# A change to a kernel

A Trainium2 kernel in raw Bass. Each change is traced through the code before it is run; then its result is given, and at the end why.

## The inputs

From the reference program:

~~~python
kernel_name = 'mk_prb_d2_jaxref_r8_79e052'
~~~

The reference program's inputs, by name, type and shape:

~~~text
L0_attn_x: float32 [2, 1024, 256]
L0_attn_A_log: float32 [256, 16]
L0_attn_D_param: float32 [256]
L0_attn_x_proj_w: float32 [160, 256]
L0_attn_dt_proj_w: float32 [256, 128]
L0_attn_dt_proj_b: float32 [256]
L0_ffn_router_w: float32 [8, 256]
L0_ffn_gate_w: float32 [8, 176, 256]
L0_ffn_up_w: float32 [8, 176, 256]
L0_ffn_down_w: float32 [8, 256, 176]
L1_attn_wq_sem: float32 [256, 1024]
L1_attn_wk_sem: float32 [256, 1024]
L1_attn_wq_geo: float32 [256, 1024]
L1_attn_wk_geo: float32 [256, 1024]
L1_attn_wv: float32 [256, 2048]
L1_attn_wo: float32 [2048, 256]
L1_attn_gate_logit: float32 [16]
L1_ffn_gate_w: float32 [60, 256]
L1_ffn_shared_gate_w: float32 [1, 256]
L1_ffn_w13: float32 [60, 352, 256]
L1_ffn_w2: float32 [60, 256, 176]
L1_ffn_se_gate_up_w: float32 [1408, 256]
L1_ffn_se_down_w: float32 [256, 704]
~~~

## The kernel

This version passes the check below. Parts that the changes do not touch are left out, as marked.

~~~python
from contextlib import ExitStack
import numpy as np
import concourse.bass as bass
from concourse import mybir
F32 = mybir.dt.float32
F32R = mybir.dt.float32r
BF16 = mybir.dt.bfloat16
I32 = mybir.dt.int32
U32 = mybir.dt.uint32
ALU = mybir.AluOpType
ACT = mybir.ActivationFunctionType
AX = mybir.AxisListType
P = 128
BATCH, SEQ, D = 2, 1024, 256
T = BATCH * SEQ
NT = T // P
DC = D // P
NG = 4
GT = NT // NG
EPS = 1e-5
STATES, RANK = 16, 128
XD = RANK + 2 * STATES
INNER = 176
IC = INNER // 2
E0, E1 = 8, 60
K1 = 4
SHARED = 4
# ... lines 28 to 30 left out
RING = 4
GU_BANK, DN_BANK = (5, 3), (7, 2)
HEADS, QK = 16, 64
class Route:
    def __init__(self, tiles_n, slots, result, etab_dram, w13_dram, w2_dram, routed, n_weights):
        self.tiles_n, self.routed, self.n_weights = tiles_n, routed, n_weights
# ... lines 37 to 43 left out
def build(nc, x_in, a_log, d_param, xproj, dtproj, dt_bias, router0, w13_0, w2_0,
          router1, w13_1, w2_1, wqkv, wo_h, gate_logit, rope, out, only0=False):
    ctx = ExitStack()
    with ctx:
        def sb(name, shape, dt=F32):
            return ctx.enter_context(nc.sbuf_tensor(name, shape, dt))
        def sem(name):
            return ctx.enter_context(nc.semaphore(name))
        def dram(name, shape, dt=F32):
            return nc.dram_tensor(name, shape, dt).ap()
        ps = ctx.enter_context(nc.psum_tensor("ps", [P, 8, 512], F32))
        bc_rows = dram("bc_rows", [2 * STATES, T])
        sorted1 = dram("sorted1", [TILES1 * P, D])
        result1 = dram("result1", [TILES1 * P, D])
        etab1 = dram("etab1", [P, 1], I32)
        sorted0 = dram("sorted0", [TILES0 * P, D])
        result0 = dram("result0", [TILES0 * P, D])
        etab0 = dram("etab0", [P, 1], I32)
        xr = sb("xr", [P, NT, D])
        xn = sb("xn", [P, NT, D])
        ident = sb("ident", [P, P])
        ident_b = sb("ident_b", [P, P], BF16)
        before = sb("before", [P, P], BF16)
# ... lines 67 to 73 left out
        def sb0(name, shape, dt=F32):
            return base0.enter_context(nc.sbuf_tensor(name, shape, dt))
        zeros = sb0("zeros", [P, 2048])
        xnT = sb0("xnT", [P, DC, T])
        delta = sb0("delta", [P, DC, T])
        dx = sb0("dx", [P, DC, T])
        xpw = sb0("xpw", [P, DC, XD])
        dtw = sb0("dtw", [P, D])
        dtb = sb0("dtb", [P, DC])
        alog = sb0("alog", [P, DC, STATES])
        aneg = sb0("aneg", [P, DC, STATES])
        dpar = sb0("dpar", [P, DC])
        rw0 = sb0("rw0", [P, DC, E0])
        decay = sb0("decay", [P, 2, DC, SEQ])
        state = sb0("state", [P, 2, DC, SEQ])
        brow = sb0("brow", [P, 2, SEQ])
        crow = sb0("crow", [P, 2, SEQ])
        sq = state[:, 0].rearrange("p c t -> p (c t)")
        sp_x = decay[:, 0].rearrange("p c t -> p (c t)")
        sp_e = decay[:, 1].rearrange("p c t -> p (c t)")
        sp_s = state[:, 0].rearrange("p c t -> p (c t)")
        sp_z = state[:, 1].rearrange("p c t -> p (c t)")
        dtT = brow[:, :, :].rearrange("p a t -> p (a t)")
        bcT = crow[0:2 * STATES, :, :].rearrange("p a t -> p (a t)")
        def ring_buffers(r, n, alloc):
            r.w13 = alloc(f'w13r{n}', [P, RING, DC, 2 * INNER])
            r.w2 = alloc(f'w2r{n}', [IC, RING, 2, D])
            r.xs = alloc(f'xs{n}', [P, RING, D])
            r.xt = alloc(f'xt{n}', [P, 2, D])
            r.th = alloc(f'th{n}', [P, 2, INNER])
            r.ga = alloc(f'ga{n}', [P, 2, INNER])
            r.hh = alloc(f'hh{n}', [P, 2, INNER])
            r.ht = alloc(f'ht{n}', [IC, 2, 2, P])
            r.yy = alloc(f'yy{n}', [P, RING, D])
            r.got = alloc(f'got{n}', [P, 4, D])
        def route_buffers(r, n, e, k, alloc, el, keep_alloc):
            r.E = e
            r.K = k
# ... lines 112 to 125 left out
            r.tiles = alloc(f'tiles{n}', [P, e])
# ... lines 127 to 132 left out
            r.ecoli = keep_alloc(f'ecoli{n}', [P, 1], I32)
            r.ecmp = alloc(f'ecmp{n}', [P, e])
            r.logits_ready = sem(f'logits_ready{n}')
            r.step = sem(f'route_step{n}')
            r.ranks_ready = sem(f'ranks_ready{n}')
            r.m_ready = sem(f'm_ready{n}')
            r.slots_ready = sem(f'slots_ready{n}')
            r.scattered = sem(f'scattered{n}')
            r.tiles_known = sem(f'tiles_known{n}')
            r.table_stored = sem(f'table_stored{n}')
            r.table_loaded = sem(f'table_loaded{n}')
            r.zeroed = sem(f'zeroed{n}')
            r.etab = keep_alloc(f'etabrow{n}', [1, 192], I32)
            r.x_loaded = [sem(f'tokens_loaded{n}_{q}') for q in range(RING)]
            r.w13_loaded = [sem(f'w13_loaded{n}_{q}') for q in range(RING)]
            r.w2_loaded = [sem(f'w2_loaded{n}_{q}') for q in range(RING)]
            r.shared_added = sem(f'shared_added{n}')
            r.xt_ready = sem(f'xt_ready{n}')
            r.xt_copied = sem(f'xt_copied{n}')
            r.gu_ready = sem(f'gu_ready{n}')
            r.tanh_ready = sem(f'tanh_ready{n}')
            r.act_step = sem(f'gated{n}')
            r.h_done = sem(f'h_done{n}')
            r.ht_ready = sem(f'ht_ready{n}')
            r.ht_copied = sem(f'ht_copied{n}')
            r.dn_done = sem(f'dn_done{n}')
            r.y_copied = sem(f'y_copied{n}')
            r.stored = [sem(f'y_stored{n}_{q}') for q in range(RING)]
            r.gathered = [sem(f'gathered{n}_{q}') for q in range(4)]
# ... lines 162 to 168 stand in the diff
        ctx1 = ExitStack()
        xnr = sbk("xnr", [P, DC, T], F32R)
        xnl = sbk("xnl", [P, DC, T], F32R)
        xnT1 = sbk("xnT1", [P, DC, T])
        gsc = sbk("gsc", [P, 2, HEADS])
        rowsum = sbk("rowsum", [P, 2, 8])
        rinv = sbk("rinv", [P, 2, 8])
        negmax = sbk("negmax", [P, 2, 8])
        rw1 = sbk("rw1", [P, DC, E1 + 1])
        keep1 = {}
        def alloc_keep1(name, shape, dt=F32):
            return sbk(name, shape, dt)
        kslot = alloc_keep1
        att = ExitStack()
        def sba(name, shape, dt=F32):
            return att.enter_context(nc.sbuf_tensor(name, shape, dt))
        slot_w = kslot("slot1", [P, K1, NT], U32)
        weight_w = kslot("weight1", [P, NT, 8])
        ecoli_w = kslot("ecoli1", [P, 1], I32)
        etab_w = kslot("etabrow1", [1, 192], I32)
        kept = {"slot1": slot_w, "weight1": weight_w, "ecoli1": ecoli_w, "etabrow1": etab_w}
        wraw = sba("wraw", [P, 3, DC, P])
        wr = sba("wr", [P, 2, DC, P], F32R)
        wl = sba("wl", [P, 2, DC, P], F32R)
        wv = sba("wv", [P, DC, P])
        woraw = sba("woraw", [P, D])
        wo = sba("wo", [P, D])
        rope_t = sba("rope_t", [P, 2, SEQ])
        qkr = sba("qkr", [P, 2, 2, SEQ], F32R)
        qkl = sba("qkl", [P, 2, 2, SEQ], F32R)
# ... lines 199 to 203 left out
        staged = sba("staged", [P, D])
# ... lines 205 to 207 left out
        def sbo(name, shape, dt=F32):
            return over.enter_context(nc.sbuf_tensor(name, shape, dt))
        pb = sbo("pb", [P, 2, SEQ])
# ... lines 211 to 213 left out
        R1 = Route(ALL1, sorted1, result1, etab1, w13_1, w2_1, TILES1, E1 + SHARED)
        route_buffers(R1, 1, E1, K1, lambda n, sh, dt=F32: over2.enter_context(nc.sbuf_tensor(n, sh, dt)), E1 + 1,
# ... lines 216 to 219 left out
        ring_buffers(R1, 1, lambda n, sh, dt=F32: over3.enter_context(nc.sbuf_tensor(n, sh, dt)))
        over3.close()
        ctx1.close()
        s_x = [sem(f"x_loaded{g}") for g in range(NG)]
# ... lines 224 to 245 left out
        s_hc = sem("hc_ready")
        s_ysum = sem("y_summed")
# ... lines 248 to 290 left out
        def route_dve(v, r):
# ... lines 292 to 307 left out
            for k in range(r.K):
# ... lines 309 to 311 left out
            if r.K == 1:
                step(v.tensor_copy(r.m[:], r.hot[:, 0]))
            else:
                step(v.tensor_tensor(r.m[:], r.hot[:, 0], r.hot[:, 1], ALU.add))
                for k in range(2, r.K):
# ... lines 317 to 325 left out
            step(v.tensor_copy(r.tiles[:], r.cnti[:]))
            step(v.tensor_tensor_scan(r.upto[:], r.ecmp[:], r.tiles[:], 0.0, ALU.mult, ALU.add))
            step(v.tensor_tensor(r.base[:], r.upto[:], r.tiles[:], ALU.subtract))
# ... lines 329 to 335 left out
            for k in range(r.K):
# ... lines 337 to 354 left out
        def route_pool(g, r):
            g.wait_ge(r.zeroed, 16 * r.zero_dmas)
            g.wait_ge(r.slots_ready, 1)
            for k in range(r.K):
# ... lines 359 to 361 left out
        def route_sp(sp, r):
# ... lines 363 to 365 left out
            sp.dma_start(r.etab[0:1, 0:r.routed], r.etab_dram[0:r.routed, :].rearrange("p o -> o p")).then_inc(r.table_loaded, 16)
            sp.wait_ge(r.table_loaded, 16)
            sp.wait_ge(r.scattered, 16 * NT * r.K)
        def zero_fill(sp, r):
            rows = 1024
            total = r.routed * P
            r.zero_dmas = -(-total // rows)
            for q in range(r.zero_dmas):
                n = min(rows, total - q * rows)
                sp.dma_start(r.slots[q * rows:q * rows + n, :].rearrange("(p a) d -> p (a d)", p=P),
                             zeros[:, 0:n * D // P]).then_inc(r.zeroed, 16)
        def tile_steps(eng, r, fn):
            first_shared, end = r.routed // RING, r.tiles_n // RING
            def out(i):
                for q in range(RING):
                    def kind(a, s=i * RING + q):
                        return None if s < a or s - a >= r.tiles_n else 'routed' if s - a < r.routed else 'shared'
                    fn(i, q, kind)
            def loop(lo, hi, what):
                with eng.Fori(lo, hi) as i:
                    for q in range(RING):
# ... lines 387 to 389 left out
            loop(2, first_shared, 'routed')
# ... lines 391 to 396 left out
        def experts_sp(sp, r):
            def fn(i, q, kind):
                s = i * RING + q
                if kind(0):
                    if kind(0) == 'routed':
                        e = sp.value_load(r.etab[0:1, bass.ds(s, 1)], min_val=0, max_val=r.n_weights - 1)
                    w(sp, r.gu_ready, s - 3)
                    if kind(0) == 'routed':
                        sp.dma_start(r.xs[:, q], r.slots[bass.ds(s * P, P), :]).then_inc(r.x_loaded[q], 16)
                        sp.dma_start(r.w13[:, q], r.w13_dram[bass.ds(e, 1)].rearrange("o p c n -> (o p) c n")).then_inc(r.w13_loaded[q], 16)
                    else:
                        token_tile = i - r.routed // RING
                        sp.dma_start(r.xs[:, q], xn[:, bass.ds(token_tile, 1), :].rearrange("p o d -> p (o d)")).then_inc(r.x_loaded[q], 16)
                        if isinstance(i, int) and s < r.routed + SHARED:
                            sp.dma_start(r.w13[:, q], r.w13_dram[r.E + q]).then_inc(r.w13_loaded[q], 16)
            tile_steps(sp, r, fn)
        def experts_pool(g, r):
            def load(i, q):
                s = i * RING + q
# ... lines 416 to 419 left out
            for q in range(RING):
                load(0, q)
            with g.Fori(1, r.routed // RING) as i:
                for q in range(RING):
                    load(i, q)
            if r.tiles_n > r.routed:
                for q in range(SHARED):
                    g.wait_ge(r.dn_done, r.routed + q - 3)
                    g.dma_start(r.w2[:, q], r.w2_dram[r.E + q]).then_inc(r.w2_loaded[q], 16)
        def experts_pe(pe, r):
            uses = r.routed // RING
            def fn(i, q, kind):
                s = i * RING + q
                if kind(0):
                    pe.wait_ge(r.x_loaded[q], (i + 1) * 16)
                    w(pe, r.xt_copied, s)
                    for c in range(DC):
                        last = pe.transpose(ps[:, 4, c * P:(c + 1) * P], r.xs[:, q, c * P:(c + 1) * P], ident[:])
                    last.then_inc(r.xt_ready, 1)
                if kind(1):
                    b = (q - 1) % RING
                    turn = i + (q - 1) // RING
                    if kind(1) == 'routed' or isinstance(i, int) and turn == uses:
# ... lines 443 to 445 left out
                    for c in range(DC):
                        last = pe.matmul(ps[:, GU_BANK[b % 2], 0:2 * INNER], r.xt[:, b % 2, c * P:(c + 1) * P], r.w13[:, b, c],
                                         start=c == 0, stop=c == DC - 1)
                    last.then_inc(r.gu_ready, 1)
                if kind(2):
                    b = (q - 2) % RING
                    pe.wait_ge(r.h_done, s - 1)
                    w(pe, r.ht_copied, s - 2)
                    for c in range(2):
                        last = pe.transpose(ps[0:IC, 6, c * P:(c + 1) * P], r.hh[:, b % 2, c * IC:(c + 1) * IC], ident[:])
                    last.then_inc(r.ht_ready, 1)
                if kind(3):
                    b = (q - 3) % RING
                    turn = i + (q - 3) // RING
                    pe.wait_ge(r.ht_copied, s - 2)
                    if kind(3) == 'routed':
# ... lines 462 to 464 left out
                    else:
                        if isinstance(i, int) and turn == uses:
                            pe.wait_ge(r.w2_loaded[b], (turn + 1) * 16)
                        if b == 0:
                            if isinstance(i, int) and turn == uses:
                                pe.wait_ge(r.y_copied, r.routed)
# ... lines 471 to 473 left out
                    for c in range(2):
                        last = pe.matmul(ps[:, bank, 0:D], r.ht[:, b % 2, c], r.w2[:, b, c],
# ... lines 476 to 478 left out
        def experts_act(act, r):
            def fn(i, q, kind):
                s = i * RING + q
                if kind(0):
                    act.wait_ge(r.xt_ready, s + 1)
                    w(act, r.gu_ready, s - 1)
                    act.copy(r.xt[:, q % 2], ps[:, 4, 0:D]).then_inc(r.xt_copied, 1)
                if kind(1):
# ... lines 487 to 489 left out
                    act.activation(r.th[:, b], ps[:, GU_BANK[b], 0:INNER], ACT.Tanh, scale=0.5).then_inc(r.tanh_ready, 1)
                if kind(3) == 'routed':
                    b = (q - 3) % RING
                    act.wait_ge(r.dn_done, s - 2)
                    w(act, r.stored[b], (i + (q - 3) // RING) * 16)
                    act.copy(r.yy[:, b], ps[:, DN_BANK[b % 2], 0:D]).then_inc(r.y_copied, 1)
                if kind(4) == 'routed':
                    b = (q - 4) % RING
                    act.wait_ge(r.y_copied, s - 3)
                    act.dma_start(r.result[bass.ds((s - 4) * P, P), :], r.yy[:, b]).then_inc(r.stored[b], 16)
            tile_steps(act, r, fn)
        def experts_dve(v, r):
            def add_result(i, k):
                n = i * r.K + k
                v.wait_ge(r.gathered[k], 16 * (i + 1))
                w(v, r.added, n)
                if k == 0:
                    v.wait_ge(r.shared_added, i + 1)
                xi = xr[:, bass.ds(i, 1), :].rearrange("p o d -> p (o d)")
                v.scalar_tensor_tensor(xi, r.got[:, k, :], r.weight[:, bass.ds(i, 1), k], xi, ALU.mult, ALU.add).then_inc(r.added, 1)
            def fn(i, q, kind):
                s = i * RING + q
                if kind(1):
                    b = (q - 1) % 2
                    v.wait_ge(r.tanh_ready, s)
                    v.scalar_tensor_tensor(r.ga[:, b], r.th[:, b], 1.0, ps[:, GU_BANK[b], 0:INNER], ALU.add, ALU.mult).then_inc(r.act_step, 1)
                    v.wait_ge(r.act_step, s)
                    w(v, r.ht_ready, s - 2)
                    v.scalar_tensor_tensor(r.hh[:, b], r.ga[:, b], 0.5, ps[:, GU_BANK[b], INNER:2 * INNER], ALU.mult, ALU.mult).then_inc(r.h_done, 1)
                if kind(2):
                    b = (q - 2) % 2
                    v.wait_ge(r.ht_ready, s - 1)
                    w(v, r.dn_done, s - 3)
                    v.tensor_copy(r.ht[:, b].rearrange("p c t -> p (c t)"), ps[0:IC, 6, 0:2 * P]).then_inc(r.ht_copied, 1)
                if kind(3) == 'shared' and q == 2:
                    token_tile = i - 1 - r.routed // RING
                    v.wait_ge(r.dn_done, s - 2)
                    xi = xr[:, bass.ds(token_tile, 1), :].rearrange("p o d -> p (o d)")
                    v.scalar_tensor_tensor(xi, ps[:, DN_BANK[0], 0:D], r.weight[:, bass.ds(token_tile, 1), r.K], xi,
                                           ALU.mult, ALU.add).then_inc(r.shared_added, 1)
                if r.tiles_n > r.routed and (not isinstance(i, int) and kind(0) == 'shared' or isinstance(i, int) and i >= r.tiles_n // RING):
                    add_result(i - 2 - r.routed // RING, q)
            tile_steps(v, r, fn)
        def gather_pool(g, r):
            for q in range(RING):
                g.wait_ge(r.stored[q], 16 * r.routed // RING)
            n = 0
            for i in range(NT):
                for k in range(r.K):
                    if n >= 4:
                        g.wait_ge(r.added, n - 3)
# ... lines 541 to 556 stand in the diff
        def chunks(qt):
            return [(chunk_of(qt) + j // 4, j, min(j + 4, qt + 1)) for j in range(0, qt + 1, 4)]
        CHUNKS = 12
        def use7(it, n):
            return 5 + 5 * it + n + 1
        OUT1, W2, W3, OUT0, W0, W1, VHALF = range(7)
        def use6(it, n):
            return 7 * it + n - 1 if not (isinstance(it, int) and it == ITS) else 7 * it + n - 2
        def heads_loop(eng, body):
            for b in range(BATCH):
                body(0, b, False)
            with eng.Fori(1, HEADS - 1) as h:
                for b in range(BATCH):
                    body(h, b, False)
            for b in range(BATCH):
                body(HEADS - 1, b, b == BATCH - 1)
        def first(it):
            return isinstance(it, int) and it == 0
        def three(pe, out_ap, a_r, a_l, b_r, b_l, start, stop):
            pe.matmul(out_ap, a_r, b_r, start=start, stop=False)
            pe.matmul(out_ap, a_l, b_r, start=False, stop=False)
            return pe.matmul(out_ap, a_r, b_l, start=False, stop=stop)
        def att_pe(pe):
            def scores(it, qt, buf):
                w(pe, s_exp, 8 * it + qt - 1)
                if qt == 4:
                    w(pe, s_ql, 4 * it + 4)
                if qt == 8:
                    w(pe, s_ql, 4 * it + 6)
                qn = qt % 8
# ... lines 587 to 597 left out
            def piece(p, target_b, count):
                w(pe, s_e7, count - 1)
                which, half = p % 2, p // 2
                sl = slice(target_b * SEQ + half * 512, target_b * SEQ + half * 512 + 512)
# ... lines 602 to 604 left out
            def v_half(half, bank, target_b, s_fill):
                for i in range(4):
                    t0 = target_b * SEQ + (half * 4 + i) * P
# ... lines 608 to 610 left out
            def transposes(it, qt):
                w(pe, s_exp, 8 * it + qt + 1)
                for ci, j0, j1 in chunks(qt):
# ... lines 614 to 623 left out
                    for j in range(j0, j1):
                        last = pe.transpose(ps[:, 4 + ci % 2, (j - j0) * P:(j - j0 + 1) * P], pb[:, qt % 2, j * P:(j + 1) * P], ident[:])
# ... lines 626 to 632 left out
            def project_out(which, count):
                w(pe, s_e6, count - 1)
                for a in range(2):
                    sl = slice((2 * (which % 2) + a) * P, (2 * (which % 2) + a + 1) * P)
                    last = pe.matmul(ps[:, 6, a * D:(a + 1) * D], ot[:, sl], wo[:], start=True, stop=True)
# ... lines 638 to 644 left out
            pe.wait_ge(s_split, 2 * NG)
# ... lines 646 to 655 left out
            def body(h, b, last):
                it = 2 * h + b
                for qt in range(8):
# ... lines 659 to 665 left out
                    if qt in (2, 3, 5, 6) and not last:
                        if qt == 2 and b == BATCH - 1:
# ... lines 668 to 750 left out
        def att_dve(dve):
# ... lines 752 to 775 left out
            def add_out(which, b_out, count):
                dve.wait_ge(s_b6, count)
                for a in range(2):
                    qn = 2 * which + a
                    i = b_out * 8 + qn
                    last = dve.scalar_tensor_tensor(xr[:, i, :], ps[:, 6, a * D:(a + 1) * D], rinv[:, b_out, qn:qn + 1], xr[:, i, :], ALU.mult, ALU.add)
# ... lines 782 to 842 left out
        def att_pool(g):
# ... lines 844 to 853 left out
            def body(h, b, last):
# ... lines 855 to 857 left out
                g.tensor_copy(slot_cols[:].unsqueeze(2), R1.slot[:, 2 * b:2 * b + 2, bass.ds(h, 1)]).then_inc(s_cols, 1)
# ... lines 859 to 863 left out
                for k in range(2):
                    g.indirect_dma_start(R1.slots, bass.IndirectOffsetOnAxis(ap=slot_cols[:, k:k + 1], axis=0),
                                         staged[:], None).then_inc(R1.scattered, 16)
                g.wait_ge(R1.scattered, 32 * it + 32)
# ... lines 868 to 876 left out
                sp.wait_ge(s_ws, h)
                sp.dma_start(wraw[:], wqkv[bass.ds(h, 1)].rearrange("o p a c n -> (o p) a c n")).then_inc(s_wraw, 16)
                sp.wait_ge(s_wos, h)
                sp.dma_start(woraw[:], wo_h[bass.ds(h, 1)].rearrange("o p n -> (o p) n")).then_inc(s_wor, 16)
        block = ctx.enter_context(nc.Block())
        @block.sync
        def _(sp):
            for g in range(NG):
                sp.dma_start(xr[:, g * GT:(g + 1) * GT, :],
                             x_in[g * GT * P:(g + 1) * GT * P, :].rearrange("(i p) d -> p i d", p=P)).then_inc(s_x[g], 16)
            sp.dma_start(xpw[:], xproj).then_inc(s_par, 16)
            sp.dma_start(dtw[:], dtproj).then_inc(s_par, 16)
            sp.dma_start(dtb[:], dt_bias).then_inc(s_par, 16)
            sp.dma_start(alog[:], a_log).then_inc(s_par, 16)
            sp.dma_start(dpar[:], d_param).then_inc(s_par, 16)
            sp.dma_start(rw0[:], router0).then_inc(s_par, 16)
            sp.wait_ge(s_const, 1)
            zero_fill(sp, R0)
            zero_fill(sp, R1)
            sp.wait_ge(s_xdc, 8)
            sp.dma_start(bc_rows, bcT).then_inc(s_bc, 16)
            route_sp(sp, R0)
            sp.wait_ge(s_bc, 16)
            sp.wait_ge(s_dp, 8)
            for b in range(BATCH):
                with sp.Fori(0, STATES // 2) as j:
                    for q in range(2):
                        it = b * STATES + j * 2 + q
                        sp.wait_ge(s_hc, it + 1)
# ... lines 906 to 911 stand in the diff
                sp.dma_start(rw1[:], router1).then_inc(s_par1, 16)
                sp.dma_start(rope_t[:], rope).then_inc(s_par1, 16)
                sp.dma_start(gsc[:, 0, :], gate_logit.to_broadcast([P, HEADS])).then_inc(s_par1, 16)
                sp.dma_start(gsc[:, 1, :], gate_logit.to_broadcast([P, HEADS])).then_inc(s_par1, 16)
                att_sp(sp)
                route_sp(sp, R1)
                sp.wait_ge(s_e6, use6(ITS, W3))
                sp.wait_ge(s_e7, use7(ITS - 2, 4))
                experts_sp(sp, R1)
                for q in range(NG):
                    sp.wait_ge(R1.shared_added, (q + 1) * GT)
                    sp.wait_ge(R1.added, (q + 1) * GT * K1)
                    sp.dma_start(out[q * GT * P:(q + 1) * GT * P, :].rearrange("(i p) d -> p i d", p=P),
                                 xr[:, q * GT:(q + 1) * GT, :]).then_inc(s_out, 16)
                sp.wait_ge(s_out, 16 * NG)
                for q in range(RING):
                    sp.wait_ge(R1.stored[q], 16 * R1.routed // RING)
                sp.wait_ge(R1.zeroed, 16 * R1.zero_dmas)
            if only0:
                sp.wait_ge(R0.added, NT)
                sp.dma_start(out.rearrange("(i p) d -> p i d", p=P), xr[:]).then_inc(s_out, 16)
                sp.wait_ge(s_out, 16)
            for q in range(RING):
                sp.wait_ge(R0.stored[q], 16 * R0.tiles_n // RING)
            sp.wait_ge(R0.zeroed, 16 * R0.zero_dmas)
        @block.gpsimd
        def _(g):
            n = [0]
            def step(ins):
                n[0] += 1
                ins.then_inc(s_const, 1)
                g.wait_ge(s_const, n[0])
            step(g.memset(zeros[:], 0.0))
            step(g.memset(neg_half[:], -0.5))
            step(g.memset(zero_b[:], 0.0))
            step(g.memset(ones_b[:], 1.0))
            step(g.memset(ident[:], 0.0))
            step(g.affine_select(out=ident[:], in_=ident[:], compare_op=ALU.not_equal, fill=1.0, base=0,
                                 pattern=[[-1, P]], channel_multiplier=1))
            step(g.tensor_copy(ident_b[:], ident[:]))
            step(g.affine_select(out=before[:], in_=ones_b[:], compare_op=ALU.is_gt, fill=0.0, base=0,
                                 pattern=[[1, P]], channel_multiplier=-1))
            step(g.iota(iota_e[:], [[1, E1]], base=0, channel_multiplier=0, allow_small_or_imprecise_dtypes=True))
            step(g.iota(iota_p[:], [[1, 1]], base=0, channel_multiplier=1, allow_small_or_imprecise_dtypes=True))
            for q in range(NG):
                g.wait_ge(s_var, q + 1)
                g.tensor_tensor(stat[:, 3, q * GT:(q + 1) * GT], stat[:, 2, q * GT:(q + 1) * GT],
                                neg_half[:, q * GT:(q + 1) * GT], ALU.pow).then_inc(s_rstd, 1)
            route_pool(g, R0)
            g.wait_ge(R0.scattered, 16 * NT)
            g.wait_ge(s_delta, 2)
            for b in range(BATCH):
                with g.Fori(0, STATES // 2) as j:
# ... lines 965 to 971 stand in the diff
            gather_pool(g, R0)
            if only0:
                return
            for q in range(NG):
                g.wait_ge(s_var, NG + q + 1)
                g.tensor_tensor(stat[:, 3, q * GT:(q + 1) * GT], stat[:, 2, q * GT:(q + 1) * GT],
                                neg_half[:, q * GT:(q + 1) * GT], ALU.pow).then_inc(s_rstd, 1)
            g.wait_ge(s_xn, 2 * NG)
            g.affine_select(out=maskb[:], in_=zero_b[:], compare_op=ALU.is_ge, fill=-1e9, base=0,
                            pattern=[[-1, P]], channel_multiplier=1).then_inc(s_mask, 1)
            g.wait_ge(s_mask, 1)
            g.wait_ge(R1.zeroed, 16 * R1.zero_dmas)
            g.wait_ge(R1.slots_ready, 1)
            att_pool(g)
            g.wait_ge(s_e6, use6(ITS, W3))
            g.wait_ge(s_e7, use7(ITS - 2, 4))
            experts_pool(g, R1)
            gather_pool(g, R1)
        N_CONST = 10
        @block.vector
        def _(v):
            def ln(first):
                for q in range(NG):
                    sl = slice(q * GT, (q + 1) * GT)
                    st = first + 5 * q
                    def step(ins, m):
                        ins.then_inc(s_ln, 1)
                        v.wait_ge(s_ln, st + m)
# ... lines 1000 to 1005 stand in the diff
                    step(v.tensor_tensor(xn[:, sl, :], xr[:, sl, :], stat[:, 1, sl].unsqueeze(2).to_broadcast([P, GT, D]), ALU.add), 3)
                    s3 = (sw[:].rearrange("p a n -> p (a n)") if first else sq[:, 0:GT * D]).rearrange("p (i d) -> p i d", d=D)
                    step(v.tensor_tensor(s3, xn[:, sl, :], xn[:, sl, :], ALU.mult), 4)
                    step(v.tensor_reduce(stat[:, 0, sl], s3, AX.X, ALU.add), 5)
                    v.tensor_scalar(stat[:, 2, sl], stat[:, 0, sl], 1.0 / D, EPS, ALU.mult, ALU.add).then_inc(s_var, 1)
                    v.wait_ge(s_rstd, first // (5 * NG) * NG + q + 1)
                    v.tensor_tensor(xn[:, sl, :], xn[:, sl, :], stat[:, 3, sl].unsqueeze(2).to_broadcast([P, GT, D]), ALU.mult)\
                        .then_inc(s_xn, 1)
            ln(0)
            for q in range(NG):
                v.wait_ge(s_xnT_ps, q + 1)
                for c in range(DC):
                    last = v.tensor_copy(xnT[:, c, q * 512:(q + 1) * 512], ps[:, (q % 2) * 2 + c, :])
                last.then_inc(s_xnT, 1)
            v.wait_ge(s_const, N_CONST)
            v.memset(R0.ecmp[:], 1.0)
            step = route_dve(v, R0)
            v.tensor_tensor(R0.weight[:, :, 0], R0.top[:, :, 1], R0.top[:, :, 0], ALU.subtract).then_inc(s_spa, 1)
            v.wait_ge(s_spa, 2)
            v.tensor_scalar(R0.weight[:, :, 0], R0.weight[:, :, 1], 1.0, None, ALU.add).then_inc(s_spa, 1)
            v.wait_ge(s_spa, 3)
            v.reciprocal(R0.weight[:, :, 0], R0.weight[:, :, 0]).then_inc(s_spa, 1)
            v.wait_ge(s_spa, 4)
            for b in range(BATCH):
                m = [10 * b]
                def sstep(ins):
                    m[0] += 1
                    ins.then_inc(s_sp, 1)
                    v.wait_ge(s_sp, m[0])
                dl = delta[:, :, b * SEQ:(b + 1) * SEQ]
                def two(a):
                    return a.rearrange("p (c t) -> p c t", c=DC)
                v.wait_ge(s_spa, 4 + b + 1)
                sstep(v.tensor_scalar(sp_z, sp_e, 2.0, None, ALU.add))
                sstep(v.reciprocal(sp_z, sp_z))
                sstep(v.tensor_tensor(sp_s, sp_e, sp_z, ALU.mult))
                sstep(v.tensor_tensor(sp_z, sp_s, sp_s, ALU.mult))
                sstep(v.tensor_scalar(sp_e, sp_z, COEF[4], COEF[3], ALU.mult, ALU.add))
                sstep(v.tensor_tensor(sp_e, sp_e, sp_z, ALU.mult))
                sstep(v.scalar_tensor_tensor(sp_e, sp_e, COEF[2], sp_z, ALU.add, ALU.mult))
                sstep(v.scalar_tensor_tensor(sp_e, sp_e, COEF[1], sp_z, ALU.add, ALU.mult))
                sstep(v.scalar_tensor_tensor(sp_e, sp_e, COEF[0], sp_s, ALU.add, ALU.mult))
                sstep(v.scalar_tensor_tensor(dl, two(sp_x), 0.0, two(sp_e), ALU.max, ALU.add))
                v.tensor_tensor(dx[:, :, b * SEQ:(b + 1) * SEQ], dl, xnT[:, :, b * SEQ:(b + 1) * SEQ], ALU.mult).then_inc(s_delta, 1)
            v.wait_ge(s_delta, 2)
            for q in range(2):
                last = v.memset(decay[:, q, :, 0:1], 0.0)
            last.then_inc(s_hc, 2)
            for b in range(BATCH):
                with v.Fori(0, STATES // 2) as j:
                    for q in range(2):
                        it = b * STATES + j * 2 + q
                        flat = state[:, q].rearrange("p c t -> p (c t)")
                        v.wait_ge(s_row[q], (b * (STATES // 2) + j + 1) * 32)
                        v.wait_ge(s_dbx, it + 1)
                        v.wait_ge(s_dec, it + 1)
# ... lines 1062 to 1068 stand in the diff
                for c in range(DC):
                    last = v.scalar_tensor_tensor(delta[:, c, b * SEQ:(b + 1) * SEQ], xnT[:, c, b * SEQ:(b + 1) * SEQ],
                                                  dpar[:, c:c + 1], ps[:, 2 * c:2 * c + 2, :].rearrange("p a t -> p (a t)"), ALU.mult, ALU.add)
                last.then_inc(s_yT, 1)
            for i in range(NT // 2):
                v.wait_ge(s_yT_ps, i + 1)
                v.tensor_tensor(xr[:, 2 * i:2 * i + 2, :], xr[:, 2 * i:2 * i + 2, :],
# ... lines 1076 to 1083 stand in the diff
            for q in range(NG):
                sl = slice(q * 512, (q + 1) * 512)
                v.wait_ge(s_xnT1, q + 1)
                v.tensor_copy(xnr[:, :, sl], xnT1[:, :, sl]).then_inc(s_split, 1)
                v.wait_ge(s_split, 2 * q + 1)
                v.tensor_tensor(xnl[:, :, sl], xnT1[:, :, sl], xnr[:, :, sl].bitcast(F32), ALU.subtract).then_inc(s_split, 1)
            gs = [0]
            def gstep(ins):
                gs[0] += 1
                ins.then_inc(s_gate, 1)
                v.wait_ge(s_gate, gs[0])
            v.wait_ge(s_gact, 1)
            gstep(v.tensor_scalar(gsc[:], gsc[:], 1.0, None, ALU.add))
            gstep(v.reciprocal(gsc[:], gsc[:]))
            gstep(v.tensor_scalar(gsc[:, 1, :], gsc[:, 1, :], -1.0, 1.0, ALU.mult, ALU.add))
            gstep(v.tensor_scalar(gsc[:], gsc[:], QK ** -0.5, None, ALU.mult))
            v.memset(R1.ecmp[:], 1.0)
            step = route_dve(v, R1)
            soft = R1.rank[:].rearrange("p e i -> p (e i)").rearrange("p (i e) -> p i e", e=E1)
            top0 = R1.top[:, :, 0:1]
            v.tensor_tensor(soft, R1.logit[:, :, 0:E1], top0.to_broadcast([P, NT, E1]), ALU.subtract).then_inc(s_w1, 1)
            v.tensor_tensor(R1.weight[:, :, 0:K1], R1.top[:, :, 0:K1], top0.to_broadcast([P, NT, K1]), ALU.subtract).then_inc(s_w1, 1)
            v.memset(R1.weight[:, :, K1:], 0.0).then_inc(s_w1, 1)
            v.wait_ge(s_w1a, 3)
            v.tensor_reduce(R1.weight[:, :, 5], soft, AX.X, ALU.add).then_inc(s_w1, 1)
            v.tensor_scalar(R1.weight[:, :, K1], R1.weight[:, :, K1], 1.0, None, ALU.add).then_inc(s_w1, 1)
            v.wait_ge(s_w1, 5)
            v.reciprocal(R1.weight[:, :, K1:6], R1.weight[:, :, K1:6]).then_inc(s_w1, 1)
            v.wait_ge(s_w1, 6)
            v.tensor_tensor(R1.weight[:, :, 0:K1], R1.weight[:, :, 0:K1], R1.weight[:, :, 5:6].to_broadcast([P, NT, K1]), ALU.mult).then_inc(s_w1, 1)
# ... lines 1114 to 1117 left out
            experts_dve(v, R1)
        @block.scalar
        def _(act):
# ... lines 1121 to 1124 left out
            for q in range(4):
# ... lines 1126 to 1128 left out
                act.copy(bcT[:, q * 512:(q + 1) * 512], ps[0:2 * STATES, (2 * q + 1) % 4, :]).then_inc(s_xdc, 1)
            act.wait_ge(s_spa, 1)
            act.activation(R0.weight[:, :, 1], R0.weight[:, :, 0], ACT.Exp).then_inc(s_spa, 1)
            for b in range(BATCH):
                if b:
                    act.wait_ge(s_sp, 10)
                for c in range(DC):
                    for q in range(2):
                        m = b * 4 + c * 2 + q
                        act.wait_ge(s_dp, m + 1)
                        act.activation(sp_x[:, c * SEQ + q * 512:c * SEQ + (q + 1) * 512], ps[:, m % 4, :], ACT.Identity,
# ... lines 1140 to 1147 left out
            for b in range(BATCH):
                with act.Fori(0, STATES // 2) as j:
                    for q in range(2):
                        it = b * STATES + j * 2 + q
                        act.wait_ge(s_hc, it + 1)
                        for c in range(DC):
                            last = act.activation(decay[:, q, c, 1:SEQ], delta[:, c, b * SEQ + 1:(b + 1) * SEQ], ACT.Exp,
                                                  scale=aneg[:, c, bass.ds(j * 2 + q, 1)])
                        last.then_inc(s_dec, 1)
            experts_act(act, R0)
            if only0:
                return
            for q in range(NG):
# ... lines 1161 to 1167 left out
            act.activation(R1.rank[:], R1.rank[:], ACT.Exp).then_inc(s_w1a, 1)
            act.activation(R1.weight[:, :, 0:K1], R1.weight[:, :, 0:K1], ACT.Exp).then_inc(s_w1a, 1)
            act.activation(R1.weight[:, :, K1], R1.logit[:, :, E1], ACT.Exp, scale=-1.0).then_inc(s_w1a, 1)
            att_act(act)
            experts_act(act, R1)
        @block.tensor
        def _(pe):
            pe.wait_ge(s_const, N_CONST)
            for q in range(NG):
# ... lines 1177 to 1179 left out
                for c in range(DC):
                    for i in range(GT):
                        last = pe.transpose(ps[:, (q % 2) * 2 + c, i * P:(i + 1) * P], xn[:, q * GT + i, c * P:(c + 1) * P], ident[:])
                last.then_inc(s_xnT_ps, 1)
            pe.wait_ge(s_xnT, NG)
# ... lines 1185 to 1189 left out
            last.then_inc(R0.logits_ready, 1)
            for q in range(4):
                for w in range(2):
                    n = 2 * q + w
                    if n >= 4:
                        pe.wait_ge(s_xdc, n - 3)
                    rows = P if w == 0 else 2 * STATES
                    for c in range(DC):
                        last = pe.matmul(ps[0:rows, n % 4, :], xpw[:, c, w * P:w * P + rows], xnT[:, c, q * 512:(q + 1) * 512],
                                         start=c == 0, stop=c == DC - 1)
                    last.then_inc(s_xd, 1)
            pe.wait_ge(s_xdc, 8)
            for b in range(BATCH):
                for c in range(DC):
                    for q in range(2):
                        m = b * 4 + c * 2 + q
                        if m >= 4:
                            pe.wait_ge(s_dpc, m - 3)
                        pe.matmul(ps[:, m % 4, :], dtw[:, c * P:(c + 1) * P], dtT[:, b * SEQ + q * 512:b * SEQ + (q + 1) * 512],
                                  start=True, stop=True).then_inc(s_dp, 1)
                if b == 0:
                    route_pe(pe, R0)
            pe.wait_ge(s_dpc, 10)
            for q in range(4):
                last = pe.matmul(ps[:, q, :], ident[:], zeros[:, 0:512], start=True, stop=False, skip_group_check=True)
            last.then_inc(s_ysum, 2)
            for b in range(BATCH):
                if b:
                    pe.wait_ge(s_yT, b)
                    for q in range(4):
                        last = pe.matmul(ps[:, q, :], ident[:], zeros[:, 0:512], start=True, stop=False, skip_group_check=True)
                with pe.Fori(0, STATES // 2) as j:
                    for q in range(2):
# ... lines 1223 to 1229 stand in the diff
            for i in range(NT // 2):
                if i >= 2:
                    pe.wait_ge(s_yadd, i - 1)
                for a in range(2):
                    for c in range(DC):
                        tt = 2 * i + a
                        last = pe.transpose(ps[:, i % 2, a * D + c * P:a * D + (c + 1) * P], delta[:, c, tt * P:(tt + 1) * P], ident[:])
                last.then_inc(s_yT_ps, 1)
            experts_pe(pe, R0)
            if only0:
                return
            for q in range(NG):
                pe.wait_ge(s_xn, NG + q + 1)
                if q >= 2:
                    pe.wait_ge(s_xnT1, q - 1)
                for c in range(DC):
                    for i in range(GT):
                        last = pe.transpose(ps[:, (q % 2) * 2 + c, i * P:(i + 1) * P], xn[:, q * GT + i, c * P:(c + 1) * P], ident[:])
                last.then_inc(s_xnT1_ps, 1)
            pe.wait_ge(s_xnT1, NG)
            pe.wait_ge(s_par1, 64)
            for i in range(NT):
                for c in range(DC):
                    last = pe.matmul(ps[:, 4 + i // 8, (i % 8) * (E1 + 1):(i % 8 + 1) * (E1 + 1)], xnT1[:, c, i * P:(i + 1) * P],
                                     rw1[:, c, :], start=c == 0, stop=c == DC - 1)
            last.then_inc(R1.logits_ready, 1)
            route_pe(pe, R1)
            att_pe(pe)
            experts_pe(pe, R1)
def layouts(v):
# ... lines 1260 to 1262 left out
    def w13_of(gate, up):
        w = np.concatenate([gate, up], axis=1).transpose(0, 2, 1)
        return c(w.reshape(-1, DC, P, 2 * INNER).transpose(0, 2, 1, 3))
    def w2_of(w):
        return c(w.transpose(0, 2, 1).reshape(-1, 2, IC, D).transpose(0, 2, 1, 3))
    se_g, se_u = v['L1_ffn_se_gate_up_w'][:SHARED * INNER], v['L1_ffn_se_gate_up_w'][SHARED * INNER:]
    w13l1 = np.concatenate([v['L1_ffn_w13'], np.concatenate([se_g.reshape(SHARED, INNER, D), se_u.reshape(SHARED, INNER, D)], axis=1)])
    w2l1 = np.concatenate([v['L1_ffn_w2'], v['L1_ffn_se_down_w'].reshape(D, SHARED, INNER).transpose(1, 0, 2)])
# ... lines 1271 to 1277 left out
    ang = inv[:, None] * np.arange(SEQ, dtype=np.float32)[None]
    cos, sin = np.cos(ang).astype(np.float32), np.sin(ang).astype(np.float32)
    rope = np.stack([np.concatenate([np.ones((QK, SEQ), np.float32), cos, cos]),
                     np.concatenate([np.zeros((QK, SEQ), np.float32), -sin, sin])], axis=1)
    return {
        'x': c(v['L0_attn_x'].reshape(T, D)), 'a_log': feat(v['L0_attn_A_log']), 'd_param': c(v['L0_attn_D_param'].reshape(DC, P).T),
# ... lines 1284 to 1286 left out
        'w13_1': w13_of(w13l1[:, :INNER], w13l1[:, INNER:]), 'w2_1': w2_of(w2l1),
        'wqkv': c(np.stack([q, k, wv], axis=2)), 'wo_h': c(v['L1_attn_wo'].reshape(HEADS, P, D)),
# ... lines 1289 to 1291 left out
def kernel(**inputs):
# ... lines 1293 to 1296 left out
    for name, a in layouts({k: np.asarray(a) for k, a in inputs.items()}).items():
        arrays[f"in_{name}"] = a
        args.append(nc.dram_tensor(f"in_{name}", a.shape, mybir.dt.from_np(a.dtype), kind="ExternalInput").ap())
    args.append(nc.dram_tensor("out_0", (T, D), F32, kind="ExternalOutput").ap())
    build(nc, *args, only0=ONLY0)
    r = _run(nc, [arrays], core_ids=[0])
    return r.results[0]["out_0"].reshape(BATCH, SEQ, D)
~~~

## The check

Each version is built for the chip and then run in the instruction-level simulator with its race detector on. The run must end, and the outputs must be finite and agree with the reference within bounds. A version can fail by a data race, a semaphore race, a deadlock, NaN or inf, wrong values, a read of memory that it has not written, or a refusal by the build. The simulator fills memory that was never written with NaN and refuses most reads of bytes that still belong to an earlier tile.

## Change 1, to the kernel above

~~~diff
--- before.py
+++ after.py
@@ -162,7 +162,13 @@
             r.added = sem(f'added{n}')
         R0 = Route(TILES0, sorted0, result0, etab0, w13_0, w2_0, TILES0, E0)
         route_buffers(R0, 0, E0, 1, sb0, E0, sb0)
-        ring_buffers(R0, 0, sb0)
+        hc = sb0("hc", [P, 2, DC, SEQ])
+        hc_flat = hc[:].rearrange("p q c t -> p (q c t)")
+        w13_size = RING * DC * 2 * INNER
+        shared_memory = {
+            'w13r0': hc_flat[:, 0:w13_size].rearrange("p (r c n) -> p r c n", r=RING, c=DC),
+            'xs0': hc_flat[:, w13_size:w13_size + RING * D].rearrange("p (r d) -> p r d", r=RING)}
+        ring_buffers(R0, 0, lambda name, shape, dt=F32: shared_memory[name] if name in shared_memory else sb0(name, shape, dt))
         base0.close()
         def sbk(name, shape, dt=F32):
             return ctx1.enter_context(nc.sbuf_tensor(name, shape, dt))
@@ -541,16 +547,15 @@
                     g.indirect_dma_start(r.got[:, n % 4, :], None, r.result[:, :],
                                          bass.IndirectOffsetOnAxis(ap=r.slot[:, k, i:i + 1], axis=0)).then_inc(r.gathered[n % 4], 16)
                     n += 1
-        def gather_dve(v, r):
-            n = 0
-            for i in range(NT):
+        def gather_dve(v, r, tiles):
+            for i in tiles:
                 for k in range(r.K):
+                    n = i * r.K + k
                     v.wait_ge(r.gathered[n % 4], 16 * (n // 4 + 1))
                     if k > 0:
                         v.wait_ge(r.added, n)
                     v.scalar_tensor_tensor(xr[:, i, :], r.got[:, n % 4, :], r.weight[:, i, k:k + 1], xr[:, i, :],
                                            ALU.mult, ALU.add).then_inc(r.added, 1)
-                    n += 1
         ITS = BATCH * HEADS
         def chunk_of(qt):
             return qt if qt < 4 else 4 + 2 * (qt - 4)
@@ -906,6 +911,7 @@
                         for rows, off in ((brow, 0), (crow, STATES)):
                             sp.dma_start(rows[:, q, :], bc_rows[bass.ds(j * 2 + q + off, 1), b * SEQ:(b + 1) * SEQ]
                                          .to_broadcast([P, SEQ])).then_inc(s_row[q], 16)
+            sp.wait_ge(s_ysum, 2 + BATCH * STATES)
             experts_sp(sp, R0)
             if not only0:
                 sp.wait_ge(s_xn, 2 * NG)
@@ -965,7 +971,7 @@
                     for q in range(2):
                         it = b * STATES + j * 2 + q
                         g.wait_ge(s_row[q], (b * (STATES // 2) + j + 1) * 32)
-                        g.wait_ge(s_ysum, it + 1)
+                        g.wait_ge(s_hc, it + 1)
                         g.tensor_tensor(state[:, q], dx[:, :, b * SEQ:(b + 1) * SEQ],
                                         brow[:, q, :].unsqueeze(1).to_broadcast([P, DC, SEQ]), ALU.mult).then_inc(s_dbx, 1)
             experts_pool(g, R0)
@@ -1000,6 +1006,7 @@
                     if first == 0:
                         v.wait_ge(s_x[q], 16)
                     else:
+                        gather_dve(v, R0, range(q * GT, (q + 1) * GT))
                         v.wait_ge(R0.added, GT * (q + 1))
                     step(v.tensor_reduce(stat[:, 0, sl], xr[:, sl, :], AX.X, ALU.add), 1)
                     step(v.tensor_scalar(stat[:, 1, sl], stat[:, 0, sl], -1.0 / D, None, ALU.mult), 2)
@@ -1062,7 +1069,8 @@
                         v.tensor_tensor_scan(flat, decay[:, q].rearrange("p c t -> p (c t)"), flat, 0.0,
                                              ALU.mult, ALU.add).then_inc(s_scan, 1)
                         v.wait_ge(s_scan, it + 1)
-                        v.tensor_tensor(state[:, q], state[:, q],
+                        v.wait_ge(s_ysum, it + 1)
+                        v.tensor_tensor(hc[:, q], state[:, q],
                                         crow[:, q, :].unsqueeze(1).to_broadcast([P, DC, SEQ]), ALU.mult).then_inc(s_hc, 1)
                 v.wait_ge(s_ysum, 2 + (b + 1) * STATES)
                 v.wait_ge(s_dec, (b + 1) * STATES)
@@ -1076,8 +1084,8 @@
                                 ps[:, i % 2, :].rearrange("p (a d) -> p a d", a=2), ALU.add).then_inc(s_yadd, 1)
             experts_dve(v, R0)
             v.wait_ge(s_yadd, NT // 2)
-            gather_dve(v, R0)
             if only0:
+                gather_dve(v, R0, range(NT))
                 return
             v.wait_ge(R1.zeroed, 16 * R1.zero_dmas)
             ln(5 * NG)
@@ -1223,7 +1231,7 @@
                         pe.wait_ge(s_hc, 2 + b * STATES + j * 2 + q + 1)
                         for c in range(DC):
                             for h in range(2):
-                                last = pe.matmul(ps[:, 2 * c + h, :], ident[:], state[:, q, c, h * 512:(h + 1) * 512],
+                                last = pe.matmul(ps[:, 2 * c + h, :], ident[:], hc[:, q, c, h * 512:(h + 1) * 512],
                                                  start=False, stop=True, skip_group_check=True)
                         last.then_inc(s_ysum, 1)
             pe.wait_ge(s_yT, 2)
~~~

### Trace

1. The diff, hunk by hunk.
 - Buffers: `hc` `[P, 2, DC, SEQ]` is new. `w13r0` and `xs0` become views of `hc_flat`.
 - `gather_dve` takes `tiles`, with `n = i * r.K + k`. It touches `R0.gathered`, `R0.added` and `xr`.
 - SP gains `sp.wait_ge(s_ysum, 2 + BATCH * STATES)` before `experts_sp(sp, R0)`.
 - Pool waits on `s_hc` instead of `s_ysum` before writing `state[:, q]`.
 - `ln` with `first` nonzero calls `gather_dve` for four tiles per group.
 - DVE waits on `s_ysum` and writes its product into `hc[:, q]`.
 - The whole gather before the second `ln` goes away, except under `only0`.
 - PE reads `hc[:, q, c, ...]`, banks 0 to 3.

2. Do the views fit and index correctly? `w13_size` = 4·2·352 = 2816 elements and `xs0` takes 1024, so 3840 of `hc`'s 4096. The names match `alloc(f'w13r{n}', ...)` and `alloc(f'xs{n}', ...)` for n = 0. Split shapes are (4, 2, 352) and (4, 256), so `r.w13[:, b, c]` is `[P, 352]` and `r.xs[:, q]` is `[P, 256]`. All steps stay inside a partition, and partitions come from dim 0. Growth is 16384 − 15360 = 1024 bytes per partition. The printed large buffers come to roughly 183 KB, well below the about 208 KiB the Trainium skill gives as usable, so the small growth needs no sum.

3. Is `state[:, q]` free when Pool writes it? DVE sets `s_hc` to 2 after the memsets, and product `it` raises it to it+3. Pool at it = 0 and 1 needs 1 and 2, both met. It has also waited `s_delta` 2, so the `sp_s` and `sp_z` work is over. At it = 2 it needs 3, which is product 0, the last reader of `state[:, 0]`. At it = 16 it needs 17, given by product 14 (14+3). At it = 31 it needs 32, given by product 29. PE no longer reads `state`. This closes on `.then_inc(s_hc, 1)` at the product.

4. Is `hc[:, q]` free when DVE writes it? PE's zeroing matmuls give `s_ysum` = 2, and matmul group `it` gives it+3. DVE needs it+1: 1 and 2 for the first trips, then 3 at it = 2 from group 0, and 32 at it = 31 from group 29. Each is the previous reader of the same half. PE waits `s_hc` ≥ it+3, which is the product it reads. PE group 16 waits `s_yT` 1, and DVE reaches that after `s_ysum` 18, which is group 15. No cycle is found there.

5. Are `brow`, `crow` and `decay` still protected? SP and ACT still wait `s_hc` ≥ it+1. Product it−2 follows the scan that read `decay`, and that scan follows `s_dbx` ≥ it−1, where Pool had finished with `brow`. Closed by `v.wait_ge(s_dbx, it + 1)`.

6. Can the expert loads overwrite a live `hc`? SP waits 34 on `s_ysum`; the total is 2 + 32, as the zeroing for b = 1 carries no increment. So all PE reads of `hc`, and the DVE products before them, are done before the first `r.xs` or `r.w13` DMA. PE reads those views only after `x_loaded` (and the weight waits). `r.w2` remains separate, so Pool's early loads do not touch `hc`.

7. Next the moved gather. NT = 2048/128 = 16, NG = 4, GT = 4, and `R0.K` = 1, so n = i. Slots and counts: tile 0 waits `gathered[0]` ≥ 16, tile 5 waits `gathered[1]` ≥ 32, tile 15 waits `gathered[3]` ≥ 64. These agree with the Pool side, and `added` ends at 16. Indexing closes.

8. Does the interleaving with `ln` still let Pool and DVE progress? Pool's program is `gather_pool(g, R0)` in full, and only afterwards `for q in range(NG): g.wait_ge(s_var, NG + q + 1)` with the `ALU.pow` that does `.then_inc(s_rstd, 1)`. Inside the gather, `if n >= 4: g.wait_ge(r.added, n - 3)`.
 DVE, q = 0: adds tiles 0 to 3, so `added` = 4. `v.wait_ge(R0.added, 4)` passes. The reduction steps run, `s_var` becomes 5, and then `v.wait_ge(s_rstd, first // (5 * NG) * NG + q + 1)` with `first` = 20 demands 1·4 + 0 + 1 = 5.
 Pool: gathers 0 to 3 go freely; n = 4, 5, 6, 7 need `added` 1, 2, 3, 4, all met. n = 8 needs `added` ≥ 5.

9. Who can supply either value? `added` = 5 comes from DVE's tile 4, in `gather_dve` for q = 1, placed after the q = 0 `s_rstd` wait. `s_rstd` stands at 4 from the first norm; 5 comes from Pool's second pow loop, placed after gathers 8 to 15. `experts_dve(v, R0)` has `tiles_n == routed`, so `add_result` never runs for R0 and adds nothing to `added`. The Trainium skill says each engine has its own instruction stream, and the waits here sit in program order, so neither engine can pass its wait. The cycle is DVE on `s_rstd` ≥ 5, Pool on `R0.added` ≥ 5.
 In the old order, the whole `gather_dve(v, R0)` ran before `ln(5 * NG)`, bringing `added` to 16 before any second-layer `s_rstd` wait. That removal is what exposes the cycle.

10. Could some branch avoid it? Only `only0` returns earlier with a full gather, and `kernel` passes `only0=ONLY0`, whose value is not printed; the added in-`ln` gather and the layer-1 path are evidently the live one. SP, ACT and PE then stall too: SP waits `s_xn` 8, and PE waits `s_xn` 5.

11. Weighing: the scan section and the `hc` reuse are ordered by steps 3 to 6, with no race found before the second norm. The cycle of steps 8 and 9 does not depend on timing and is met on every schedule, at group 0 of the second `ln`. The forecast is a hang with Pool stopped before gather 8.

Verdict before the run: it deadlocks (chance of passing: 3 in 100).

### Result

The version deadlocked.

~~~text
DeadlockException: Deadlock detected!
simulate(): machine quiescent with 61 timeline(s) still parked — deadlock:
  core 0 I-1103: parked on SemWait { wait: SyncWait { sync_type: semaphore, id: 141, ant_name: Some("added0"), wait_mode: sem_ge_imm, wait_value: Some(5), wait_reg: None }, receive_overhead_ns: 8 }
  core 0 I-2308: parked on SemWait { wait: SyncWait { sync_type: semaphore, id: 193, ant_name: Some("rstd_ready"), wait_mode: sem_ge_imm, wait_value: Some(5), wait_reg: None }, receive_overhead_ns: 7 }
  core 0 I-3757: parked on SemWait { wait: SyncWait { sync_type: semaphore, id: 222, ant_name: Some("xn1T_in_psum"), wait_mode: sem_ge_imm, wait_value: Some(1), wait_reg: None }, receive_overhead_ns: 8 }
[cut]
~~~

## Trying a fix

Step 9 found this fault: I-1103 is Pool parked on `added0` 5, and I-2308 is DVE parked on `rstd_ready` 5; `xn1T_in_psum` 1 is downstream, and the message is cut. Pool must interleave its gathers with its second `pow` loop, keeping the grouped `ln`.

~~~diff
--- before.py
+++ after.py
@@ -537,15 +537,14 @@
                     add_result(i - 2 - r.routed // RING, q)
             tile_steps(v, r, fn)
-        def gather_pool(g, r):
+        def gather_pool(g, r, tiles=range(NT)):
             for q in range(RING):
                 g.wait_ge(r.stored[q], 16 * r.routed // RING)
-            n = 0
-            for i in range(NT):
+            for i in tiles:
                 for k in range(r.K):
+                    n = i * r.K + k
                     if n >= 4:
                         g.wait_ge(r.added, n - 3)
                     g.indirect_dma_start(r.got[:, n % 4, :], None, r.result[:, :],
                                          bass.IndirectOffsetOnAxis(ap=r.slot[:, k, i:i + 1], axis=0)).then_inc(r.gathered[n % 4], 16)
-                    n += 1
         def gather_dve(v, r, tiles):
             for i in tiles:
@@ -976,8 +975,11 @@
                                         brow[:, q, :].unsqueeze(1).to_broadcast([P, DC, SEQ]), ALU.mult).then_inc(s_dbx, 1)
             experts_pool(g, R0)
-            gather_pool(g, R0)
             if only0:
+                gather_pool(g, R0)
                 return
+            gather_pool(g, R0, range(GT))
             for q in range(NG):
+                if q + 1 < NG:
+                    gather_pool(g, R0, range((q + 1) * GT, (q + 2) * GT))
                 g.wait_ge(s_var, NG + q + 1)
                 g.tensor_tensor(stat[:, 3, q * GT:(q + 1) * GT], stat[:, 2, q * GT:(q + 1) * GT],
@@ -1012,5 +1014,5 @@
                     step(v.tensor_scalar(stat[:, 1, sl], stat[:, 0, sl], -1.0 / D, None, ALU.mult), 2)
                     step(v.tensor_tensor(xn[:, sl, :], xr[:, sl, :], stat[:, 1, sl].unsqueeze(2).to_broadcast([P, GT, D]), ALU.add), 3)
-                    s3 = (sw[:].rearrange("p a n -> p (a n)") if first else sq[:, 0:GT * D]).rearrange("p (i d) -> p i d", d=D)
+                    s3 = sq[:, 0:GT * D].rearrange("p (i d) -> p i d", d=D)
                     step(v.tensor_tensor(s3, xn[:, sl, :], xn[:, sl, :], ALU.mult), 4)
                     step(v.tensor_reduce(stat[:, 0, sl], s3, AX.X, ALU.add), 5)
~~~

Gathers for group q+1 need `added` at most 4(q+1), which DVE supplies before its `s_rstd` wait for group q, so the cycle is gone. New overlap is the risk: `sw`, likely an attention buffer over layer-0 memory, could overwrite live gather data, so the squares go to dead `state` through `sq`. By the printed sizes `xnT1` covers only `delta` and `dx`. Left-out allocations keep some doubt; a pass is likely. Chance of passing: 82 in 100.

The patched version passed the check.

The run confirms that the cycle is gone; the patched version was not run on a chip. The patch cures the fault and keeps the grouped adds and the `hc` reuse, though the waits on `r.stored` are now repeated without need. Moving the squares from `sw` to `sq` rests on a guess at left-out lines, and no run tested that hunk alone.

## Why change 1 failed

The deciding rule is in the waits themselves: each engine's waits are met in program order, so an engine must not wait for a value that the other supplies only behind a wait of its own for something the first engine supplies after that same point. Before the change, finishing all layer-0 adds ahead of the second `ln` protected these lines. On a chip (not run) the program would hang too: the Trainium skill's debugging-hangs page lists unsatisfiable semaphore waits as a cause.

The trace in hindsight. The forecast was right, by the true cause. Steps 8 and 9 decided it and hold. The recounts hold too: 3840 of 4096 elements, growth 1024 bytes, `s_ysum` total 34, product 29 giving 32, tile 15 waiting for 64. Step 2's "roughly 183 KB" counts, as it says, only the printed large buffers; that everything fits is shown by the run, for which the build found space. Step 6's "(and the weight waits)" rests on left-out lines, and step 10 on the unprinted value of `ONLY0`; the parked second-norm wait shows that the full path ran. The patched version keeps the `hc` reuse and passes, which supports steps 3 to 6 in the simulator.

To carry over. When the consumer half of a ring with back-pressure is split and interleaved with another handshake between the same two engines, walk both programs together: the producer's look-ahead (here four gathers) must reach its side of that handshake before it needs a slot freed after it.
